# A change to a kernel

A Trainium2 kernel in raw Bass. Each change is traced through the code before it is run; then its result is given, and at the end why.

## The inputs

From the reference program:

~~~python
kernel_name = 'mk_dlrm_tower_d1_rec_r8_1a3c7e'
~~~

The reference program's inputs, by name, type and shape:

~~~text
dense_ctx: float32 [1024, 16]
ids: int32 [1024, 32]
tbl_0: float32 [12500, 64]
tbl_1: float32 [1000, 64]
tbl_2: float32 [1250, 64]
tbl_3: float32 [12500, 64]
tbl_4: float32 [1250, 64]
tbl_5: float32 [1250, 64]
tbl_6: float32 [125000, 64]
tbl_7: float32 [1250, 64]
tbl_8: float32 [1250, 64]
tbl_9: float32 [1250, 64]
tbl_10: float32 [1250, 64]
tbl_11: float32 [1250, 64]
tbl_12: float32 [1250, 64]
tbl_13: float32 [125000, 64]
tbl_14: float32 [12500, 64]
tbl_15: float32 [1250, 64]
tbl_16: float32 [125000, 64]
tbl_17: float32 [1250, 64]
tbl_18: float32 [1250, 64]
tbl_19: float32 [1000, 64]
tbl_20: float32 [12500, 64]
tbl_21: float32 [12500, 64]
tbl_22: float32 [12500, 64]
tbl_23: float32 [1000, 64]
tbl_24: float32 [1250, 64]
tbl_25: float32 [1250, 64]
tbl_26: float32 [12500, 64]
tbl_27: float32 [1000, 64]
tbl_28: float32 [1000, 64]
tbl_29: float32 [1000, 64]
tbl_30: float32 [1250, 64]
tbl_31: float32 [1250, 64]
W_top1: float32 [512, 512]
b_top1: float32 [512]
W_top2: float32 [512, 256]
b_top2: float32 [256]
W_top3: float32 [256, 1]
L0_rec_kernel: float32 [64, 496, 64]
~~~

## The kernel

This version passes the check below.

~~~python
import concourse.bass as bass
from concourse import mybir
from contextlib import ExitStack
BATCH, FIELDS, EMBED, DENSE = 1024, 32, 64, 16
H1, H2 = 512, 256
P = 128
PAIRS = FIELDS * (FIELDS - 1) // 2
TILES = BATCH // P
QUARTERS = TILES // 2
QB = 2 * P
PACKS = FIELDS // 2
GROUP = 4
GROUPS = PACKS // GROUP
GW = 2 * GROUP * EMBED
W = 4 * P
RING = 12
XRING = 2 * PACKS
TRING = 3
ARING = 6
F_UNITS = [(k, j) for k in range(GROUP, PACKS) for j in range(k // GROUP)]
B_UNITS = [(g, part) for g in range(GROUPS) for part in range(2)]
NF, NBU = len(F_UNITS), len(B_UNITS)
BURST = 6
FRING = 2 * BURST
ROUNDS = NF // BURST
LAST = TILES * ROUNDS
SUMS = (8, 6)
GROUP_SUMS = 2 * sum(SUMS)
COL, GROUP_COLS, PACK_COLS, _at = {}, [], {}, 0
for _k in range(PACKS):
    if _k % GROUP == 0:
        _begin = _at
        for _what, _n in ((1, 2), (3, 6), (2, 4), ("within", 2)):
            COL[_k // GROUP, _what] = slice(_at, _at + _n * EMBED)
            _at += _n * EMBED
        GROUP_COLS.append(slice(_begin, _at))
    _begin = _at
    for _m in range(_k // GROUP * GROUP):
        COL["F", _k, _m] = slice(_at, _at + P)
        _at += P
    PACK_COLS[_k] = slice(_begin, _at)
KCOLS = _at
def z_slot(u, n):
    at = 2 * u + n
    return at % 3, at // 3
EARLY = 3
def units_of(r):
    t, at = divmod(r, ROUNDS)
    feature = [("F", t, at * BURST + n) for n in range(BURST)]
    batch = [[("B", t, 2 * g), ("B", t, 2 * g + 1)] for g in range(GROUPS)]
    if t < EARLY:
        out = []
        for x in feature:
            k, j = F_UNITS[x[2]]
            if k % GROUP == 0 and j == 0:
                out += batch[k // GROUP - 1]
            out.append(x)
        return out + (batch[-1] if at == ROUNDS - 1 else [])
    if t < TILES - 1:
        return batch[at][:1] + feature[:3] + batch[at][1:] + feature[3:]
    mine = batch[2 * at] + batch[2 * at + 1] if at < 2 else []
    return [x for n in range(BURST) for x in mine[n:n + 1] + feature[n:n + 1]]
ORDER = [units_of(r) for r in range(LAST)]
COUNT = {unit: n + 1 for n, unit in enumerate(x for units in ORDER for x in units)}
TILE_DONE = [max(COUNT["F", t, NF - 1], COUNT["B", t, NBU - 1]) for t in range(TILES)]
FILLS = []
for _t in range(TILES):
    for _g in range(GROUPS):
        _packs = [_t * PACKS + GROUP * _g + _n for _n in range(GROUP)]
        FILLS += [(_p,) for _p in _packs] if _t < EARLY and _g else [tuple(_packs)]
FILL_OF = {p: j for j, packs in enumerate(FILLS) for p in packs}
def fills_before(unit):
    kind, t, u = unit
    units = [x for r in range(t * ROUNDS, (t + 1) * ROUNDS) for x in ORDER[r]]
    at = units.index(unit)
    first = [FILL_OF[0]] if t == 0 and at == 0 else []
    if at + 1 < len(units) and units[at + 1][0] == "F":
        k, j = F_UNITS[units[at + 1][2]]
        if j == 0:
            return first + [FILL_OF[t * PACKS + k]]
    return first
def fills_due(r):
    out = []
    for t in range(1, TILES):
        begin = t * ROUNDS
        due = (begin,) if t < EARLY else (begin - 1, begin, begin, begin + 1) if t == EARLY else \
            (begin - 2, begin - 1, begin, begin + 1)
        out += [FILL_OF[t * PACKS + GROUP * g] for g, x in enumerate(due) if x == r]
    return out
def before_sums(r):
    return fills_due(r)[:1] if r > ROUNDS else []
def after_sums(r):
    return fills_due(r)[len(before_sums(r)):]
def sums_within(r, n):
    return 0 < r < 2 * ROUNDS and ORDER[r][n] == ("F", r // ROUNDS, r % ROUNDS * BURST + 2)
def halves_after(j):
    t, k = divmod(FILLS[j][0], PACKS)
    if t >= EARLY:
        return []
    if k == 0:
        return [(t - 1, NBU - 2, 0), (t - 1, NBU - 2, 1)] if t else []
    e = k - GROUP + 1
    if t and e <= 2:
        return [(t - 1, NBU - 1, 0), (t - 1, NBU - 1, 1)] if e == 1 else [(t, 0, 0), (t, 0, 1)]
    return [(t, (e - 1) // 2, (e - 1) % 2)]
def sums_after(r):
    if r < EARLY * ROUNDS:
        return []
    own = [(t, u) for kind, t, u in ORDER[r] if kind == "B"]
    return [(EARLY - 1, NBU - 2), (EARLY - 1, NBU - 1)] + own if r == EARLY * ROUNDS else own
TURN_ROUND, LAST_TURN_ROUND, PIECE_ROUND = 1, 2 * ROUNDS - 1, 2
PIECES = 4
PIECE_BANKS = (2, 2, 2, 1)
PER_QUARTER = sum(PIECE_BANKS)
def piece_after(r):
    q, at = divmod(r, 2 * ROUNDS)
    return (q - 1, at - PIECE_ROUND) if q and 0 <= at - PIECE_ROUND < PIECES else None
def turn_after(r):
    q, at = divmod(r, 2 * ROUNDS)
    if q == QUARTERS - 1 and at == LAST_TURN_ROUND:
        return q
    return q - 1 if q and at == TURN_ROUND else None
def piece_count(q, piece):
    return q * PER_QUARTER + sum(PIECE_BANKS[:piece + 1])
def prep_uses():
    out = []
    for r in range(LAST):
        if r < EARLY * ROUNDS:
            out += [("fill", j) for unit in ORDER[r] for j in fills_before(unit)]
        if turn_after(r) is not None:
            out.append(("turn", turn_after(r)))
        out += [("fill", j) for j in before_sums(r + 1) + after_sums(r + 1)]
    return out
PREP_COUNT = {use: n + 1 for n, use in enumerate(prep_uses())}
def turns():
    out = []
    for r, units in enumerate(ORDER):
        out += units
        if piece_after(r):
            out.append(("piece",) + piece_after(r))
    return out + [("piece", QUARTERS - 1, piece) for piece in range(PIECES)]
TURNS = turns()
TURN_OF = {who: a for a, who in enumerate(TURNS)}
def build(nc, ids, tables, kmat, dense, w1, b1, w2, b2, w3, sel, ident, y):
    fp32, i32 = mybir.dt.float32, mybir.dt.int32
    ALU, ACT = mybir.AluOpType, mybir.ActivationFunctionType
    ctx = ExitStack()
    with ctx:
        def sb(name, shape, dt=fp32):
            return ctx.enter_context(nc.sbuf_tensor(name, shape, dt))
        def sem(name):
            return ctx.enter_context(nc.semaphore(name))
        ids_sb = sb("ids_sb", [P, BATCH // P, FIELDS], i32)
        ident_sb = sb("ident_sb", [P, P])
        sel_sb = sb("sel_sb", [P, 62])
        w1_sb = sb("w1_sb", [P, 4, H1])
        w2_sb = sb("w2_sb", [P, H1 // P, H2])
        w3_sb = sb("w3_sb", [P, H2 // P])
        b1_sb = sb("b1_sb", [P, H1 // P])
        b2_sb = sb("b2_sb", [P, H2 // P])
        k_sb = sb("k_sb", [P, KCOLS])
        raw = sb("raw", [P, RING, GW])
        xt = sb("xt", [P, XRING, P])
        prod = sb("prod", [P, FRING, 2, W])
        prod_a = sb("prod_a", [P, ARING, 2, GW])
        zb = sb("zb", [P, TILES, P])
        zt = sb("zt", [P, 3, QB])
        zbt = sb("zbt", [P, QB])
        h1 = sb("h1", [P, H1 // P, QB])
        h2 = sb("h2", [P, H2 // P, QB])
        y_sb = sb("y_sb", [1, 2, QB])
        t_ps = ctx.enter_context(nc.psum_tensor("t_ps", [P, TRING, 2, W], fp32))
        prep_ps = ctx.enter_context(nc.psum_tensor("prep_ps", [P, W], fp32))
        z_ps = ctx.enter_context(nc.psum_tensor("z_ps", [P, W], fp32))
        ids_in, ident_in, sel_in, weights_in = sem("ids_in"), sem("ident_in"), sem("sel_in"), sem("weights_in")
        dense_in = sem("dense_in")
        group_in = [sem(f"group_in{g}") for g in range(GROUPS)]
        k_in = {k: sem(f"k_in{k}") for k in range(GROUP, PACKS)}
        gathered = [sem(f"gathered{s}") for s in range(RING * GROUP)]
        prep_done, prep_copied = sem("prep_done"), sem("prep_copied")
        t_done, prod_done, summed, z_copied = sem("t_done"), sem("prod_done"), sem("summed"), sem("z_copied")
        reduced = sem("reduced")
        layer_done, layer_copied = sem("layer_done"), sem("layer_copied")
        y_stored = [sem(f"y_stored{n}") for n in range(2)]
        block = ctx.enter_context(nc.Block())
        def slot_of(t, k):
            return (t * PACKS + k) % XRING
        def pack_copied(t, k):
            return PREP_COUNT["fill", FILL_OF[t * PACKS + k]]
        def nth(t, u):
            return t * NBU + u
        @block.sync
        def _(sp):
            sp.dma_start(ids_sb[:], ids).then_inc(ids_in, 16)
            sp.dma_start(sel_sb[:], sel).then_inc(sel_in, 16)
            for k in range(PACKS):
                if k == GROUP + 6:
                    sp.wait_ge(prep_done, PREP_COUNT["fill", FILL_OF[0]])
                if k >= 3 * GROUP:
                    sp.wait_ge(prep_done, PREP_COUNT["fill", FILL_OF[k - 2 * GROUP]])
                if k % GROUP == 0:
                    cols = GROUP_COLS[k // GROUP]
                    sp.dma_start(k_sb[:, cols], kmat[:, cols]).then_inc(group_in[k // GROUP], 16)
                if k >= GROUP:
                    cols = PACK_COLS[k]
                    sp.dma_start(k_sb[:, cols], kmat[:, cols]).then_inc(k_in[k], 16)
        @block.gpsimd
        def _(pool):
            pool.wait_ge(ids_in, 16)
            for p in range(TILES * PACKS):
                t, k = divmod(p, PACKS)
                n, at = divmod(p, GROUP)
                if n >= RING and at == 0:
                    pool.wait_ge(prod_done, COUNT["B", (n - RING) // GROUPS, 2 * ((n - RING) % GROUPS) + 1])
                for f in range(2):
                    begin = (2 * at + f) * EMBED
                    nc.gpsimd.indirect_dma_start(
                        raw[:, n % RING, begin:begin + EMBED], None, tables[2 * k + f],
                        bass.IndirectOffsetOnAxis(ap=ids_sb[:, t, 2 * k + f:2 * k + f + 1], axis=0),
                    ).then_inc(gathered[n % RING * GROUP + at], 16)
        @block.scalar
        def _(act):
            act.dma_start(ident_sb[:], ident).then_inc(ident_in, 16)
            act.dma_start(zb[:, :, GROUPS * GROUP_SUMS:P], dense).then_inc(dense_in, 16)
            def load_weights():
                for dst, src in ((w1_sb, w1), (w2_sb, w2), (w3_sb, w3), (b1_sb, b1), (b2_sb, b2)):
                    act.dma_start(dst[:], src).then_inc(weights_in, 16)
            def copy_fill(j):
                act.wait_ge(prep_done, PREP_COUNT["fill", j])
                t, n = FILLS[j][0] // PACKS, len(FILLS[j])
                if t >= 2:
                    act.wait_ge(prod_done, TILE_DONE[t - 2])
                s = FILLS[j][0] % XRING
                nc.scalar.activation(xt[:, s:s + n, :], prep_ps[:, 0:n * P], ACT.Copy).then_inc(prep_copied, 1)
            def copy_turned(q):
                act.wait_ge(prep_done, PREP_COUNT["turn", q])
                if q:
                    act.wait_ge(layer_done, piece_count(q - 1, 1))
                nc.scalar.activation(zbt[:], prep_ps[:, 0:QB], ACT.Copy).then_inc(prep_copied, 1)
            def copy_z(t):
                q, half = divmod(t, 2)
                act.wait_ge(summed, (t + 1) * ROUNDS)
                if q:
                    act.wait_ge(layer_done, piece_count(q - 1, 1))
                nc.scalar.activation(zt[:, :, half * P:(half + 1) * P], z_ps[:, 0:3 * P], ACT.Copy).then_inc(z_copied, 1)
            def sum_half(t, u, n):
                g, part = B_UNITS[u]
                own = nth(t, u) % ARING
                act.wait_ge(prod_done, COUNT["B", t, u])
                begin = g * GROUP_SUMS + part * 2 * SUMS[0] + n * SUMS[part]
                for f in range(SUMS[part]):
                    cells = prod_a[:, own, n, f * EMBED:(f + 1) * EMBED]
                    last = nc.scalar.activation(cells, cells, ACT.Copy, accum_out=zb[:, t, begin + f:begin + f + 1])
                if n:
                    last.then_inc(reduced, 1)
            def copy_layer(q, piece):
                slot = TURN_OF["piece", q, piece] % TRING
                if q == 0 and piece == 0:
                    act.wait_ge(weights_in, 80)
                for n in range(PIECE_BANKS[piece]):
                    act.wait_ge(layer_done, piece_count(q, piece) - PIECE_BANKS[piece] + n + 1)
                    if piece < 2:
                        m = 2 * piece + n
                        nc.scalar.activation(h1[:, m, :], t_ps[:, slot, n, 0:QB], ACT.Relu,
                                             bias=b1_sb[:, m:m + 1]).then_inc(layer_copied, 1)
                    elif piece == 2:
                        nc.scalar.activation(h2[:, n, :], t_ps[:, slot, n, 0:QB], ACT.Relu,
                                             bias=b2_sb[:, n:n + 1]).then_inc(layer_copied, 1)
                    else:
                        if q >= 2:
                            act.wait_ge(y_stored[q % 2], 16 * (q // 2))
                        nc.scalar.activation(y_sb[:, q % 2, :], t_ps[0:1, slot, 0, 0:QB],
                                             ACT.Copy).then_inc(layer_copied, 1)
                if piece == PIECES - 1:
                    act.wait_ge(layer_copied, piece_count(q, piece))
                    act.dma_start(y[:, q * QB:(q + 1) * QB], y_sb[:, q % 2, :]).then_inc(y_stored[q % 2], 16)
            for r in range(LAST):
                if r < EARLY * ROUNDS:
                    for n, unit in enumerate(ORDER[r]):
                        for j in fills_before(unit):
                            copy_fill(j)
                            for half in halves_after(j):
                                sum_half(*half)
                        if sums_within(r, n) and r % ROUNDS == 0:
                            copy_z(r // ROUNDS - 1)
                if piece_after(r):
                    copy_layer(*piece_after(r))
                if turn_after(r) is not None:
                    copy_turned(turn_after(r))
                for j in before_sums(r + 1):
                    copy_fill(j)
                    for half in halves_after(j):
                        sum_half(*half)
                if r >= 2 * ROUNDS and r % ROUNDS == 0:
                    copy_z(r // ROUNDS - 1)
                for j in after_sums(r + 1):
                    copy_fill(j)
                    for half in halves_after(j):
                        sum_half(*half)
                if r == ROUNDS:
                    load_weights()
                for t, u in sums_after(r):
                    for n in range(2):
                        sum_half(t, u, n)
            copy_z(TILES - 1)
            for piece in range(PIECES):
                copy_layer(QUARTERS - 1, piece)
            for n in range(2):
                act.wait_ge(y_stored[n], 16 * QUARTERS // 2)
        @block.vector
        def _(dve):
            def feature_multiply(t, u, r):
                slot, own, here = TURN_OF["F", t, u] % TRING, (t * NF + u) % FRING, slot_of(t, F_UNITS[u][0])
                if r >= 2 and u % BURST == 0:
                    dve.wait_ge(summed, r - 1)
                dve.wait_ge(t_done, COUNT["F", t, u])
                nc.vector.tensor_tensor(prod[:, own].rearrange("p n (m b) -> p (n m) b", b=P),
                                        t_ps[:, slot].rearrange("p n (m b) -> p (n m) b", b=P),
                                        xt[:, here:here + 1, :].broadcast_to([P, 2 * GROUP, P]),
                                        ALU.mult).then_inc(prod_done, 1)
            def batch_multiply(t, u):
                g, part = B_UNITS[u]
                out = prod_a[:, nth(t, u) % ARING]
                product = t_ps[:, TURN_OF["B", t, u] % TRING]
                rows = raw[:, (t * GROUPS + g) % RING, :]
                if nth(t, u) >= ARING:
                    dve.wait_ge(reduced, nth(t, u) - ARING + 1)
                dve.wait_ge(t_done, COUNT["B", t, u])
                def against_first(begin, width):
                    return nc.vector.tensor_tensor(
                        out[:, :, begin:begin + width], product[:, :, begin:begin + width],
                        rows[:, 0:width].unsqueeze(1).broadcast_to([P, 2, width]), ALU.mult)
                if part == 0:
                    against_first(0, 2 * EMBED)
                    against_first(2 * EMBED, 6 * EMBED).then_inc(prod_done, 1)
                else:
                    against_first(0, 4 * EMBED)
                    cells = slice(4 * EMBED, 6 * EMBED)
                    nc.vector.tensor_tensor(
                        out[:, :, cells].rearrange("p n (c w) -> p n c w", c=2),
                        product[:, :, cells].rearrange("p n (c w) -> p n c w", c=2),
                        rows[:, EMBED:7 * EMBED].rearrange("p (n c w) -> p n c w", n=2, c=3)[:, :, 0:3:2, :],
                        ALU.mult).then_inc(prod_done, 1)
            for r in range(LAST):
                for kind, t, u in ORDER[r]:
                    if kind == "F":
                        feature_multiply(t, u, r)
                    else:
                        batch_multiply(t, u)
        @block.tensor
        def _(pe):
            def take_turn(a):
                if a >= TRING:
                    who = TURNS[a - TRING]
                    if who[0] == "piece":
                        pe.wait_ge(layer_copied, piece_count(*who[1:]))
                    else:
                        pe.wait_ge(prod_done, COUNT[who])
                return a % TRING
            def feature_transform(t, u):
                k, j = F_UNITS[u]
                slot = take_turn(TURN_OF["F", t, u])
                pe.wait_ge(prep_copied, pack_copied(t, k))
                if t == 0:
                    pe.wait_ge(k_in[k], 16)
                for i in range(GROUP):
                    cols, x = COL["F", k, GROUP * j + i], slot_of(t, GROUP * j + i)
                    for n in range(2):
                        rows = slice(n * EMBED, (n + 1) * EMBED)
                        last = nc.tensor.matmul(t_ps[:, slot, n, i * P:(i + 1) * P], k_sb[rows, cols], xt[rows, x, :],
                                                start=True, stop=True)
                last.then_inc(t_done, 1)
            def batch_transform(t, u):
                g, part = B_UNITS[u]
                product = t_ps[:, take_turn(TURN_OF["B", t, u])]
                pe.wait_ge(prep_copied, pack_copied(t, GROUP * g + GROUP - 1))
                if t == 0:
                    pe.wait_ge(group_in[g], 16)
                def against_first(n, pack, begin):
                    cols, rows = COL[g, pack], slice(n * EMBED, (n + 1) * EMBED)
                    return nc.tensor.matmul(product[:, n, begin:begin + cols.stop - cols.start],
                                            xt[rows, slot_of(t, GROUP * g + pack), :], k_sb[rows, cols],
                                            start=True, stop=True)
                def within(n, c):
                    begin, cell, rows = COL[g, "within"].start + c * EMBED, (4 + c) * EMBED, slice(n * EMBED, (n + 1) * EMBED)
                    return nc.tensor.matmul(product[:, n, cell:cell + EMBED],
                                            xt[rows, slot_of(t, GROUP * g + 2 * n + c), :],
                                            k_sb[rows, begin:begin + EMBED], start=True, stop=True)
                if part == 0:
                    for pack, begin in ((1, 0), (3, 2 * EMBED)):
                        for n in range(2):
                            last = against_first(n, pack, begin)
                else:
                    for n in range(2):
                        against_first(n, 2, 0)
                    for c in range(2):
                        for n in range(2):
                            last = within(n, c)
                last.then_inc(t_done, 1)
            def transpose_fill(j):
                if PREP_COUNT["fill", j] > 1:
                    pe.wait_ge(prep_copied, PREP_COUNT["fill", j] - 1)
                for n, p in enumerate(FILLS[j]):
                    group, at = divmod(p, GROUP)
                    pe.wait_ge(gathered[group % RING * GROUP + at], 32 * (group // RING + 1))
                    last = nc.tensor.transpose(prep_ps[:, n * P:(n + 1) * P],
                                               raw[:, group % RING, at * P:(at + 1) * P], ident_sb[:])
                last.then_inc(prep_done, 1)
            def turn_sums(q):
                pe.wait_ge(prep_copied, PREP_COUNT["turn", q] - 1)
                pe.wait_ge(reduced, 2 * (q + 1) * NBU)
                if q == 0:
                    pe.wait_ge(dense_in, 16)
                for half in range(2):
                    last = nc.tensor.transpose(prep_ps[:, half * P:(half + 1) * P], zb[:, 2 * q + half, :], ident_sb[:])
                last.then_inc(prep_done, 1)
            def feature_sums(r):
                t, at = divmod(r, ROUNDS)
                pe.wait_ge(prod_done, COUNT["F", t, at * BURST + BURST - 1])
                if at == 0 and t:
                    pe.wait_ge(z_copied, t)
                three = [(u, n) for u in range(at * BURST, (at + 1) * BURST) for n in range(2)]
                for x in range(0, len(three), 3):
                    for u, n in three[x:x + 3]:
                        group, pos = z_slot(u, n)
                        weights, src = sel_sb[:, 30 - 2 * pos:62 - 2 * pos], prod[:, (t * NF + u) % FRING, n, :]
                        nc.tensor.matmul(z_ps[32 * group:32 * group + 32, 0:3 * P], weights, src[:, 0:3 * P],
                                         start=(pos == 0), stop=(pos == 15))
                        last = nc.tensor.matmul(z_ps[3 * 32:P, group * P:(group + 1) * P], weights, src[:, 3 * P:W],
                                                start=(pos == 0 and group == 0), stop=(pos == 15 and group == 2))
                last.then_inc(summed, 1)
            def z_part(q, m, part, half=None):
                slot, n = TURN_OF["piece", q, m // 2] % TRING, m % 2
                cols = slice(0, QB) if half is None else slice(half * P, (half + 1) * P)
                z = zt[:, part, cols] if part < 3 else zbt[:, cols]
                return nc.tensor.matmul(t_ps[:, slot, n, cols], w1_sb[:, part, m * P:(m + 1) * P], z,
                                        start=(part == 3), stop=(part == 2 and half != 0))
            def last_layers(q):
                pe.wait_ge(prep_copied, PREP_COUNT["turn", q])
                pe.wait_ge(z_copied, TILES - 1)
                for piece in range(2):
                    take_turn(TURN_OF["piece", q, piece])
                    for m in (2 * piece, 2 * piece + 1):
                        z_part(q, m, 3)
                        for part in range(3):
                            z_part(q, m, part, 0)
                feature_sums(LAST - 1)
                pe.wait_ge(z_copied, TILES)
                for m in range(H1 // P):
                    for part in range(3):
                        last = z_part(q, m, part, 1)
                    last.then_inc(layer_done, 1)
                for piece in range(2, PIECES):
                    layer(q, piece)
            def layer(q, piece):
                slot = take_turn(TURN_OF["piece", q, piece])
                if piece == 0:
                    pe.wait_ge(z_copied, 2 * q + 2)
                    pe.wait_ge(prep_copied, PREP_COUNT["turn", q])
                    if q == 0:
                        pe.wait_ge(weights_in, 80)
                if piece < 2:
                    for m in (2 * piece, 2 * piece + 1):
                        for part in (3, 0, 1, 2):
                            last = z_part(q, m, part)
                        last.then_inc(layer_done, 1)
                elif piece == 2:
                    for n in range(2):
                        for t in range(H1 // P):
                            if n == 0:
                                pe.wait_ge(layer_copied, q * PER_QUARTER + t + 1)
                            last = nc.tensor.matmul(t_ps[:, slot, n, 0:QB], w2_sb[:, t, n * P:(n + 1) * P], h1[:, t, :],
                                                    start=(t == 0), stop=(t == H1 // P - 1))
                        last.then_inc(layer_done, 1)
                else:
                    for t in range(H2 // P):
                        pe.wait_ge(layer_copied, q * PER_QUARTER + H1 // P + t + 1)
                        last = nc.tensor.matmul(t_ps[0:1, slot, 0, 0:QB], w3_sb[:, t:t + 1], h2[:, t, :],
                                                start=(t == 0), stop=(t == H2 // P - 1))
                    last.then_inc(layer_done, 1)
            pe.wait_ge(ident_in, 16)
            for r in range(LAST):
                for n, unit in enumerate(ORDER[r]):
                    if r < EARLY * ROUNDS:
                        for j in fills_before(unit):
                            transpose_fill(j)
                    kind, t, u = unit
                    if kind == "F":
                        feature_transform(t, u)
                    else:
                        batch_transform(t, u)
                    if r == 1 and n == 0:
                        pe.wait_ge(sel_in, 16)
                    if sums_within(r, n):
                        feature_sums(r - 1)
                if piece_after(r):
                    layer(*piece_after(r))
                if turn_after(r) is not None:
                    turn_sums(turn_after(r))
                for j in before_sums(r + 1):
                    transpose_fill(j)
                if r >= 2 * ROUNDS:
                    feature_sums(r - 1)
                for j in after_sums(r + 1):
                    transpose_fill(j)
            last_layers(QUARTERS - 1)
def kernel(dense_ctx, ids, W_top1, b_top1, W_top2, b_top2, W_top3, L0_rec_kernel, **tables):
    import numpy as np
    import concourse.bacc as bacc
    from concourse.bass_utils import run_bass_kernel_spmd
    def pair(i, j):
        return i * (2 * FIELDS - 1 - i) // 2 + (j - i - 1)
    k_epf = np.ascontiguousarray(np.asarray(L0_rec_kernel).transpose(2, 1, 0))
    w1 = np.asarray(W_top1)
    kmat = np.zeros((P, KCOLS), k_epf.dtype)
    w1_rows = np.zeros((4, P, H1), w1.dtype)
    sel = np.zeros((P, 62), np.float32)
    sel[:EMBED, 30] = 1
    sel[EMBED:, 31] = 1
    for u, (k, j) in enumerate(F_UNITS):
        for n in range(2):
            group, pos = z_slot(u, n)
            for i in range(GROUP):
                begin = COL["F", k, GROUP * j + i].start
                tile, row = (i, 32 * group + 2 * pos) if i < 3 else (group, 3 * 32 + 2 * pos)
                for c in range(2):
                    p = pair(2 * (GROUP * j + i) + n, 2 * k + c)
                    kmat[n * EMBED:(n + 1) * EMBED, begin + c * EMBED:begin + (c + 1) * EMBED] = k_epf[:, p]
                    w1_rows[tile, row + c] = w1[p]
    for g in range(GROUPS):
        row, base = g * GROUP_SUMS, 2 * GROUP * g
        for packs in ((1, 3), (2, "within")):
            for n in range(2):
                rows = slice(n * EMBED, (n + 1) * EMBED)
                for what in packs:
                    begin = COL[g, what].start
                    for f in range(2 if what == "within" else 2 * what):
                        cols = slice(begin + f * EMBED, begin + (f + 1) * EMBED)
                        if what == "within":
                            pack = base + 2 * (2 * n + f)
                            p = pair(pack, pack + 1)
                            kmat[rows, cols] = k_epf[:, p].T if n else k_epf[:, p]
                        else:
                            p = pair(base + f, base + 2 * what + n)
                            kmat[rows, cols] = k_epf[:, p].T
                        w1_rows[3, row] = w1[p]
                        row += 1
    w1_rows[3, GROUPS * GROUP_SUMS:] = w1[PAIRS:]
    def tiles(a):
        a = np.asarray(a)
        return np.ascontiguousarray(a.reshape(-1, P, a.shape[1]).transpose(1, 0, 2))
    arrays = {
        "ids": tiles(ids),
        "kmat": kmat,
        "dense": tiles(dense_ctx),
        "w1": np.ascontiguousarray(w1_rows.transpose(1, 0, 2)),
        "b1": np.ascontiguousarray(np.asarray(b_top1).reshape(-1, P).T),
        "w2": tiles(W_top2),
        "b2": np.ascontiguousarray(np.asarray(b_top2).reshape(-1, P).T),
        "w3": np.ascontiguousarray(np.asarray(W_top3).reshape(-1, P).T),
        "sel": sel,
        "ident": np.eye(P, dtype=np.float32),
    }
    for f in range(FIELDS):
        arrays[f"tbl_{f}"] = np.ascontiguousarray(tables[f"tbl_{f}"])
    nc = bacc.Bacc("TRN2", target_bir_lowering=False, num_devices=1)
    aps = {n: nc.dram_tensor(n, a.shape, mybir.dt.from_np(a.dtype), kind="ExternalInput").ap()
           for n, a in arrays.items()}
    y = nc.dram_tensor("y", (1, BATCH), mybir.dt.float32, kind="ExternalOutput").ap()
    build(nc, tables=[aps.pop(f"tbl_{f}") for f in range(FIELDS)], y=y, **aps)
    r = run_bass_kernel_spmd(nc, [arrays], core_ids=[0])
    return r.results[0]["y"].reshape(BATCH, 1)
~~~

## The check

Each version is built for the chip and then run in the instruction-level simulator with its race detector on. The run must end, and the outputs must be finite and agree with the reference within bounds. A version can fail by a data race, a semaphore race, a deadlock, NaN or inf, wrong values, a read of memory that it has not written, or a refusal by the build. The simulator fills memory that was never written with NaN and refuses most reads of bytes that still belong to an earlier tile. The race detector takes semaphore waits and drains, with what follows from them, as order. Queue order serves between TensorE's matmuls and transposes, except in the row-tile case below; on another engine it does not order a compute instruction's write after an earlier compute instruction's read, whatever the distance. It also counts as data races, when nothing orders them, two engines on one PSUM bank and 32-partition quadrant, reads included; two matmuls from different row tiles of one tiling mode into one bank and quadrant; and two Pool instructions in which different Q7 cores both read or both write the same 16 partitions, the cores being counted from each operand's start partition. A wait on an engine's compute instruction covers its earlier compute instructions. Most reads of SBUF or PSUM bytes last written under another tensor's name are refused, padding included.

## Change 1, to the kernel above

~~~diff
--- before.py
+++ after.py
@@ -13,14 +13,14 @@
 GROUPS = PACKS // GROUP
 GW = 2 * GROUP * EMBED
 W = 4 * P
-RING = 12
+RING = 9
 XRING = 2 * PACKS
 TRING = 3
-ARING = 6
+ARING = 4
 F_UNITS = [(k, j) for k in range(GROUP, PACKS) for j in range(k // GROUP)]
 B_UNITS = [(g, part) for g in range(GROUPS) for part in range(2)]
 NF, NBU = len(F_UNITS), len(B_UNITS)
-BURST = 6
+BURST = 8
 FRING = 2 * BURST
 ROUNDS = NF // BURST
 LAST = TILES * ROUNDS
@@ -57,7 +57,8 @@
             out.append(x)
         return out + (batch[-1] if at == ROUNDS - 1 else [])
     if t < TILES - 1:
-        return batch[at][:1] + feature[:3] + batch[at][1:] + feature[3:]
+        mine = sum(batch, [])[3 * at:3 * at + 3]
+        return [x for n in range(0, BURST, 3) for x in mine[n // 3:n // 3 + 1] + feature[n:n + 3]]
     mine = batch[2 * at] + batch[2 * at + 1] if at < 2 else []
     return [x for n in range(BURST) for x in mine[n:n + 1] + feature[n:n + 1]]
 ORDER = [units_of(r) for r in range(LAST)]
~~~

### Trace

1. The diff, hunk by hunk.
   - `RING` 12→9: `raw` slots, the number of `gathered` semaphores (48→36), and the Pool wait.
   - `ARING` 6→4: `prod_a` slots and the DVE wait on `reduced`.
   - `BURST` 6→8: `FRING` 16, `ROUNDS` 24/8 = 3, `LAST` 24, so every round-derived schedule moves (fills, sums, pieces, turns).
   - `units_of` for tiles 3..6: three batch units per round, spread among eight features.

2. Space, per partition in bytes: ids 1024, ident 512, sel 248, w1 8192, w2 4096, w3/b1/b2 32, k_sb 15872·4 = 63488, raw 18432, xt 16384, prod 65536, prod_a 16384, zb 4096, zt 3072, zbt 1024, h1 4096, h2 2048, y_sb 2048. The total is 210712. The Trainium skill gives about 208 KiB usable on SBUF, so this fits with about 2,100 spare, and padding of the small tensors costs under 100. PSUM is unchanged at 6+1+1 banks.

3. `raw` with nine slots: could a gather overwrite rows still in use? Group n waits for `COUNT["B", (n - RING) // GROUPS, 2 * ((n - RING) % GROUPS) + 1]`. For n=9 that is B(0,1), the last reader of group 0; its transform already needed the transposes. The semaphore index and the `32 * (group // RING + 1)` target follow the same ring. Closed.

4. `prod` with 16 slots: round r writes the slots of round r-2, and `dve.wait_ge(summed, r - 1)` covers sums of r-2. In `feature_sums`, 16 entries in threes leave a chunk of one, but the flat order is unchanged, and pos runs 0..15 with the same start flags. Closed.

5. Fills: `fills_due` now meets itself. At r=10 it yields tile 3 group 3 (9+1) and tile 4 group 0 (12-2). `before_sums` takes the first and `after_sums` the second; PE, ACT and `prep_uses` all walk that order. Round 0 of a late tile reaches k=9 (group 2, due at begin), and round 1 reaches k=13 (group 3, due at begin+1). Pieces land at at=2..5 of six rounds, and turns at 1 and 5. These close.

6. `prod_a` with four slots, early tiles: B(t,3) needs (t-1,7), summed after fill 4 of tile t, which PE places before B(t,1). B(t,4) needs (t,0), summed after fill 5. B(t,6) needs (t,2), summed after fills 8 and 9. Each sum sits earlier in PE order than its consumer, so tiles 0..2 proceed.

7. The change of regime, r=9 (tile 3, round 0). ORDER[9] is B0, F0, F1, F2, B1, F3, F4, F5, B2, F6, F7: positions 0..10. On DVE `dve.wait_ge(reduced, nth(t, u) - ARING + 1)`: B(3,0) is nth 24 and needs 21; B(3,1) needs 22; B(3,2) is nth 26 and needs 23. Who makes the 23rd increment? It is unit nth 22 = (2,6). `halves_after` returns [] for `t >= EARLY`, so tile 3's first fill does not sum it. Tile 2's own fills end with (2,5), giving 22. The only place left is `sums_after(9)`, which begins with (2,6), (2,7).

8. Does ACT get to `sums_after(9)` before B(3,2) is required? In ACT's body for r=9 the first action is `copy_layer(*piece_after(r))`: divmod(9, 6) = (1, 3), hence piece (0,1). It waits for layer_done ≥ 4-2+0+1 = 3; piece (0,0) at r=8 leaves 2. PE issues `layer(0, 1)` after all units of round 9, and it opens with `take_turn`. The piece directly follows position 10 in TURNS, so TURNS[a-3] is position 8, B(3,2), and PE executes `pe.wait_ge(prod_done, COUNT[who])` for it.

9. The loop therefore closes: DVE at B(3,2) waits for `reduced` 23; ACT waits for `layer_done` 3 before it can sum (2,6); PE waits for `prod_done` of B(3,2) before piece (0,1). All three queues are in order at these waits, and no other line increments those semaphores. In the earlier version round 12 held only nth 24 and 25, needing nth 18 and 19, which tile 2's fills had summed.

10. Remaining places: from tile 4 on, a round's third batch unit needs a unit summed at the previous round's end at the latest; t=7 has four in each of its first two rounds, needing the four before. Neither is reached.

11. Ranking: no race or build refusal was found beforehand, and the cycle of step 9 holds on every schedule. The forecast is that the run will stop in round 9 with DVE, ACT and PE waiting on one another.

Verdict before the run: it deadlocks (chance of passing: 3 in 100).

### Result

The version deadlocked.

~~~text
DeadlockException: Deadlock detected!
simulate(): machine quiescent with 39 timeline(s) still parked — deadlock:
  Core 0: PE waits for DVE, DVE waits for ACT, ACT waits for PE.
  Core 0: PE is stuck at I-4281 (Matmult, kernel.
~~~

## Trying a fix

Steps 7 to 9 already found this: "PE waits for DVE, DVE waits for ACT, ACT waits for PE" matches B(3,2), `reduced` 23 and `layer_done` 3. I-4281 is likely that `prod_done` wait. Summing (2,6) and (2,7) at the end of round 8 keeps `ARING` at 4.

~~~diff
--- before.py
+++ after.py
@@ -106,8 +106,7 @@
     return [(t, (e - 1) // 2, (e - 1) % 2)]
 def sums_after(r):
-    if r < EARLY * ROUNDS:
+    if r < EARLY * ROUNDS - 1:
         return []
-    own = [(t, u) for kind, t, u in ORDER[r] if kind == "B"]
-    return [(EARLY - 1, NBU - 2), (EARLY - 1, NBU - 1)] + own if r == EARLY * ROUNDS else own
+    return [(t, u) for kind, t, u in ORDER[r] if kind == "B"]
 TURN_ROUND, LAST_TURN_ROUND, PIECE_ROUND = 1, 2 * ROUNDS - 1, 2
 PIECES = 4
~~~

Round 8 holds only batch units (2,6) and (2,7), so ACT sums them once, before piece (0,1), and `reduced` reaches 24 ahead of round 9. They need only (2,2) and (2,3) summed, which tile 2's fills do. Later rounds need sums from the previous round at the latest, and turn 3 finds 64. No space or semaphore count changes. The remaining risk is a race in the new ring sizes that the deadlock hid. Chance of passing: 88 in 100.

The patched version passed the check.

The run confirms that the cycle is gone and shows no second fault; the patched version was not run on a chip. Tying I-4281 to the `prod_done` wait was a guess at a left-out line. The patch cures the fault and keeps every line of the change. It fixes one more order: ACT must sum (2,6) and (2,7) before piece (0,1) and before the fills that it copies in its body for `r` = 9, though (2,7) is first needed in round 10.

## Why change 1 failed

The rule comes from the code: an in-order queue must make a release before it waits on work that depends on that release. Before the change, `ARING = 6` and two batch units in round 12 protected these lines: the last of them, unit 25, asked for 20, which tile 2's fills had already supplied. The Trainium skill's page on debugging hangs lists unsatisfiable semaphore waits as a cause of kernel hangs, so a chip would hang too (not run).

The trace in hindsight. The forecast was right, by the real cause. Steps 7 and 8 decided it, and their numbers recount correctly.

Step 1 is false in "three batch units per round": the eight units of a tile fall 3, 3 and 2 over its three rounds, which leaves round 9 as stated. Step 9 is false in "no other line increments those semaphores": `feature_multiply` also increments `prod_done`, `last_layers` also increments `layer_done`, and `sum_half` is called from several places for `reduced`. The cycle stands because every further increment sits behind a stuck wait in its own queue.

Recounted and correct: the 210712 bytes, piece (0,1) at round 9, and the earlier kernel's units 18 and 19. The failing run could not test steps 3, 4, 5 and 10 beyond round 9. The patched version keeps `RING = 9`, `ARING = 4` and `BURST = 8` and ran through all 24 rounds, so its pass bears them out.

To carry over. When a ring shrinks or a round gains units, recompute for each unit which release it needs, above all where the schedule changes regime. Then check whether the releasing engine must first pass a wait that depends, directly or through other engines, on that same unit.
